# A change to a kernel

A Trainium2 kernel in Tile. Each change is traced through the code before it is run; then its result is given, and at the end why.

## The inputs

From the reference program:

~~~python
kernel_name = 'mk_flamingo_gated_d1_seqx_r4_651f52'
~~~

The reference program's inputs, by name, type and shape:

~~~text
x: float32 [8, 256, 512]
ctx_2048: float32 [8, 256, 512]
g_xattn: float32 [1]
g_ffn: float32 [1]
L0_xattn_encoding: float32 [2, 1, 1, 512, 16]
L0_xattn_Wq: float32 [256, 256]
L0_xattn_bq: float32 [256]
L0_xattn_Wk: float32 [256, 256]
L0_xattn_bk: float32 [256]
L0_xattn_Wv: float32 [256, 256]
L0_xattn_bv: float32 [256]
L0_xattn_Wm: float32 [256, 256]
L0_xattn_bm: float32 [256]
L0_ffn_gate_w: float32 [512, 8]
L0_ffn_w0: float32 [8, 512, 1024]
L0_ffn_w1: float32 [8, 512, 1024]
L0_ffn_wo: float32 [8, 1024, 512]
L0_ffn_decoder_segment_ids: int32 [4, 512]
L0_ffn_decoder_positions: int32 [4, 512]
~~~

## The kernel

This version passes the check below. Parts that the changes do not touch are left out, as marked.

~~~python
from contextlib import ExitStack
import concourse.bass as bass
import concourse.tile as tile
from concourse import mybir
from concourse.masks import make_identity
from concourse._compat import with_exitstack
FP = mybir.dt.float32
AF = mybir.ActivationFunctionType
ALU = mybir.AluOpType
AX = mybir.AxisListType
PSUM = bass.MemoryType.PSUM
P = 128
B, C, N = 8, 256, 512
H, HD = 16, 16
HG = P // HD
NG = H // HG
SLOT = 32
NS = P // SLOT
CC = C // P
NCH = N // P
UNITS = 2 * NG
E, M = 8, 1024
DC = N // P
MC = M // P
NT = B * CC
TOK = B * C
EPS = 1e-5
CAP = 544
HALF = CAP // 2
CT = CAP // P
AHEAD, EARLY, LATE = 6, 432, 160
CAPS = [EARLY + LATE] + [CAP] * (E - 1)
ROWS = -(-max(c + -(-(TOK - c) // P) * P for c in CAPS) // P) * P
ROW = N + 1 + E
NOBODY = 1 << 20
I32 = mybir.dt.int32
SGN, MASK, BQ, BQ2, BK, BK2, BM, GATES, REV, NCOLS = 0, 1, 9, 11, 13, 15, 17, 19, 21, 29
NOVER = -(-(TOK - CAP) // P)
@with_exitstack
def gated_cross_attention_moe(
# ... lines 41 to 52 left out
    cols: bass.AP,
    gate_w: bass.AP,
    w0: bass.AP,
    w1: bass.AP,
    wo: bass.AP,
    out: bass.AP,
):
    nc = tc.nc
    const = ctx.enter_context(tc.tile_pool(name="const", bufs=1))
    keep = ctx.enter_context(tc.tile_pool(name="keep", bufs=1))
    xres = {}
    taken = keep.tile([P, E], FP, tag="taken", name="taken")
    all_tiles = [P, E, NOVER]
    there = keep.tile(all_tiles, FP, tag="there", name="there")
    lefts = keep.tile(all_tiles, FP, tag="lefts", name="lefts")
    n_over = keep.tile([P, 1], FP, tag="n_over", name="n_over")
    n_over_i = keep.tile([P, 1], I32, tag="n_over_i", name="n_over_i")
    ident = const.tile([P, P], FP, tag="ident", name="ident")
    make_identity(nc, ident)
    neg_half = const.tile([P, CC], FP, tag="neg_half", name="neg_half")
    nc.gpsimd.memset(neg_half, -0.5)
    col = const.tile([P, NCOLS], FP, tag="col", name="col")
    tg = const.tile([P, 2], FP, tag="tg", name="tg")
    tbm = const.tile([P, CC], FP, tag="tbm", name="tbm")
    gw = const.tile([P, DC, E], FP, tag="gw", name="gw")
    rev_w = col[:, REV : REV + E].unsqueeze(1).to_broadcast([P, CC, E])
    def steps(name, n, first, step, down=0):
        whole = const.tile([P, n], I32, tag=f"{name}_i", name=f"{name}_i")
        nc.gpsimd.iota(whole, [[step, n]], base=first, channel_multiplier=down)
        t = const.tile([P, n], FP, tag=name, name=name)
        nc.gpsimd.tensor_copy(t, whole)
        return t, whole
    base = steps("base", E, 0, ROWS)[0]
    over = const.tile([P, E, NOVER], FP, tag="over", name="over")
    step = steps("step", NOVER, 0, P)[0]
    for e in range(E):
        nc.gpsimd.tensor_scalar(over[:, e, :], step, float(e * ROWS + CAPS[e]), None, ALU.add)
    ahead = steps("ahead", E * NOVER, E * NOVER, -1)[0]
    experts = steps("experts", E, 0, 1)[0]
    row = steps("row", 1, 0, 0, 1)[0]
    number = steps("number", NT, 0, P, 1)[1]
    before = const.tile([P, P], FP, tag="before", name="before")
    nc.gpsimd.memset(before, 1.0)
    nc.gpsimd.affine_select(before, before, [[1, P]], ALU.is_gt, 0.0, base=0, channel_multiplier=-1)
    ones = const.tile([P, P], FP, tag="ones", name="ones")
    nc.gpsimd.memset(ones, 1.0)
    nc.gpsimd.tensor_copy(taken, base)
    spare = const.tile([P, 2, NS], FP, tag="spare", name="spare")
    nc.gpsimd.memset(spare, 0.0)
    for par in range(2):
        nc.gpsimd.affine_select(
            spare[:, par, :],
            spare[:, par, :],
            [[-SLOT, NS]],
            ALU.not_equal,
            1.0,
            base=-HD * (1 - par),
            channel_multiplier=1,
        )
    spare_col = const.tile([P, 2], FP, tag="spare_col", name="spare_col")
    nc.vector.tensor_reduce(spare_col, spare, AX.X, ALU.add)
    half_col = const.tile([P, 2], FP, tag="half_col", name="half_col")
    dram = ctx.enter_context(tc.tile_pool(name="dram", bufs=1, space=bass.MemoryType.DRAM))
    rows = dram.tile([E * ROWS, ROW], FP, tag="rows", name="rows")
    out_rows = out.rearrange("b c n -> (b c) n")
    class Norm:
        def __init__(self, pool, part, srcs):
            self.srcs = srcs
            self.mv = pool.tile([P, CC, 2], FP, tag="mv" + part, name="mv")
            self.st = [pool.tile([P, 6], FP, tag=f"st{part}{c}", name="st") for c in range(CC)]
            self.rstd = pool.tile([P, CC], FP, tag="rstd" + part, name="rstd")
            self.less = pool.tile([P, CC], FP, tag="less" + part, name="less")
            self.bias = pool.tile([P, CC], FP, tag="bias" + part, name="bias")
        def stats(self, c):
            nc.vector.bn_stats(self.st[c], self.srcs[c])
            nc.vector.bn_aggr(self.mv[:, c, :], self.st[c])
        def scales(self):
            nc.gpsimd.tensor_scalar(self.rstd, self.mv[:, :, 1], EPS, None, ALU.add)
            nc.gpsimd.tensor_tensor(self.rstd, self.rstd, neg_half, ALU.pow)
            nc.gpsimd.tensor_scalar(self.less, self.mv[:, :, 0], -1.0, None, ALU.mult)
            nc.gpsimd.tensor_tensor(self.bias, self.less, self.rstd, ALU.mult)
        def apply(self, eng, dst, c):
            less, rstd, bias = (t[:, c : c + 1] for t in (self.less, self.rstd, self.bias))
            if eng is nc.scalar:
                eng.activation(dst, self.srcs[c], AF.Identity, bias=bias, scale=rstd)
            else:
                eng.tensor_scalar(dst, self.srcs[c], less, rstd, ALU.add, ALU.mult)
    w_even = ctx.enter_context(tc.tile_pool(name="w_even", bufs=1))
    def load_matrix(pool, name, src, e):
        t = pool.tile([P, src.shape[1], src.shape[3]], FP, tag=name, name=name)
        nc.sync.dma_start(out=t, in_=src[bass.ds(e, 1)].rearrange("o c p m -> p (o c) m"))
        return t
    w0 = w0.rearrange("e (c p) m -> e c p m", p=P)
# ... lines 146 to 149 left out
    def matrices(e, pool):
        return tuple(load_matrix(pool, *m, e) for m in (("w0", w0), ("w1", w1), ("wo", wo)))
    def wait_for(ins, others, reason):
        for other in others:
            tc.add_manual_dep(
                ins,
                other.name,
                mybir.DependencyInfo(mybir.DependencyClass.Sync, mybir.DependencyReason.DATA),
                reason=reason,
            )
    def tiles_of(n_rows):
        return [(j, min(P, n_rows - j * P)) for j in range(-(-n_rows // P))]
    sent, groups = [], [0]
    class Rows:
        def __init__(self, pool, at, n_rows):
            self.n_rows, self.turned = n_rows, 0
            self.tiles = tiles_of(n_rows)
            self.xt = pool.tile([P, len(self.tiles), ROW], FP, tag="xt", name="xt")
            self.hT = pool.tile([P, DC, n_rows], FP, tag="hT", name="hT")
            for j, n in self.tiles:
                load = nc.sync.dma_start(
                    out=self.xt[:n, j, :], in_=rows[bass.ds(at + j * P, n), :]
                )
                wait_for(load.ins, scatters, "rows of every token")
            self.ids = [self.xt[:n, j, N : N + 1].bitcast(I32) for j, n in self.tiles]
        def turn(self, get, copy):
            if self.turned == len(self.tiles):
                return
            j, n = self.tiles[self.turned]
            self.turned += 1
            pt = get()
            for d in range(DC):
                nc.tensor.transpose(
                    pt[:, d * P : d * P + n], self.xt[:n, j, d * P : (d + 1) * P], ident[:n, :n]
# ... lines 184 to 187 left out
            )
        def turn_all(self, get, copy):
            while self.turned < len(self.tiles):
                self.turn(get, copy)
        def weights(self, e):
            return self.xt[:, :, N + 1 + e : N + 2 + e]
        def residuals(self, ys):
            self.ys = ys
            for y, at in zip(ys, self.ids):
                gather = nc.gpsimd.indirect_dma_start(
                    out=y[: at.shape[0], :],
                    out_offset=None,
                    in_=out_rows,
                    in_offset=bass.IndirectOffsetOnAxis(ap=at, axis=0),
                    bounds_check=TOK - 1,
                    oob_is_err=False,
                )
                wait_for(gather.ins, sent, "sums of the experts so far")
        def hidden(self, wg, wu, pool, sg_pool, blocks, get, later):
            self.act = pool.tile([P, MC, self.n_rows], FP, tag="act", name="act")
# ... lines 208 to 223 left out
        def gate(self, sg_pool, gu, mc, lo, step):
            sg = sg_pool.tile([P, step], FP, tag="sg", name="sg")
            nc.scalar.activation(sg, gu[0][:, :step], AF.Silu)
            nc.vector.tensor_tensor(
                self.act[:, mc, lo : lo + step], sg, gu[1][:, :step], ALU.mult
            )
        def project(self, wout, wt, get):
# ... lines 231 to 233 left out
            for j, n in self.tiles[-1:] + self.tiles[:-1]:
# ... lines 235 to 237 left out
                for mc in range(MC):
# ... lines 239 to 246 left out
                    if mc < MC - 1:
                        yield
                for i in range(parts):
                    part = y[:n, i * w : (i + 1) * w]
                    nc.vector.scalar_tensor_tensor(
# ... lines 252 to 257 left out
                    )
                scatter = nc.gpsimd.indirect_dma_start(
                    out=out_rows,
                    out_offset=bass.IndirectOffsetOnAxis(ap=self.ids[j], axis=0),
# ... lines 262 to 270 left out
    def at_once(fn, *args):
        fn(*args)
    with ExitStack() as fill:
        att, prep, ps_att = ExitStack(), ExitStack(), ExitStack()
        xp = att.enter_context(tc.tile_pool(name="att_x", bufs=3))
        wp = att.enter_context(tc.tile_pool(name="att_w", bufs=1))
        p1 = att.enter_context(tc.tile_pool(name="att_1", bufs=1))
        p2 = att.enter_context(tc.tile_pool(name="att_2", bufs=2))
        p4 = att.enter_context(tc.tile_pool(name="att_4", bufs=4))
        r1 = prep.enter_context(tc.tile_pool(name="prep_1", bufs=1, side="right"))
        r2 = prep.enter_context(tc.tile_pool(name="prep_2", bufs=2, side="right"))
        r4 = prep.enter_context(tc.tile_pool(name="prep_4", bufs=4, side="right"))
        ps_s = fill.enter_context(tc.tile_pool(name="ps_s", bufs=3, space=PSUM, side="right"))
        ps_1 = ps_att.enter_context(tc.tile_pool(name="ps_1", bufs=1, space=PSUM))
        nobody = wp.tile([P, ROW], FP, tag="nobody", name="nobody")
        nc.gpsimd.memset(nobody, 0.0)
        nc.gpsimd.memset(nobody[:, N : N + 1].bitcast(I32), NOBODY)
        vones = [
            wp.tile([P, NCH, H, 2 * HD], FP, tag=f"vones{i}", name=f"vones{i}") for i in range(2)
        ]
        for t in vones:
            nc.gpsimd.memset(t[:, :, :, HD:], 1.0)
        nms = [wp.tile([P, NCH, P], FP, tag=f"nm{par}", name=f"nm{par}") for par in range(2)]
        for t in nms:
            nc.gpsimd.memset(t, 0.0)
        def clear(e):
            at, rest = e * ROWS, CAPS[e] - CT * P
            nc.sync.dma_start(
                out=rows[at : at + CT * P, :].rearrange("(r p) c -> p r c", p=P),
                in_=nobody.unsqueeze(1).to_broadcast([P, CT, ROW]),
            )
            nc.sync.dma_start(out=rows[at + CT * P : at + CAPS[e], :], in_=nobody[:rest, :])
        def load_x(b):
            for c in range(CC):
                t = xp.tile([P, N], FP, tag=f"x{c}", name=f"x{b}_{c}")
                nc.sync.dma_start(out=t, in_=x[b, c * P : (c + 1) * P, :])
                xres[b * CC + c] = t
        def load_ctx(b):
            t = r2.tile([P, CC, N], FP, tag="ctx", name=f"ctx{b}")
            nc.sync.dma_start(out=t, in_=kv[b].rearrange("(c p) n -> p c n", p=P))
            return t
        def weight(name, src, shape, pool=r1):
            t = pool.tile(shape, FP, tag=name, name=name)
            nc.sync.dma_start(out=t, in_=src)
            return t
        def square(name, src, pool=r1):
            return weight(name, src.rearrange("(c p) o -> p c o", p=P), [P, CC, C], pool)
        ctxs = {}
        ctxs[0] = load_ctx(0)
        wk_s = square("wk", wk)
        load_x(0)
        nc.sync.dma_start(out=col, in_=cols)
        wq_s = square("wq", wq)
        f = weight("f", enc.rearrange("f p n -> p f n"), [P, 2, N])
        wv_s = square("wv", wv)
        bv_s = weight("bv", bv.rearrange("(g p) -> p g", p=P), [P, CC])
        wm_s = square("wm", wm, wp)
        nc.sync.dma_start(out=gw, in_=gate_w.rearrange("(c p) e -> p c e", p=P))
        nc.scalar.activation(tg, col[:, GATES : GATES + 2], AF.Tanh)
        nc.vector.tensor_scalar(f[:, 1, :], f[:, 1, :], col[:, SGN : SGN + 1], None, ALU.mult)
        for par in range(2):
            nc.vector.tensor_reduce(
                half_col[:, par : par + 1], col[:, MASK + par : MASK + HG : 2], AX.X, ALU.add
            )
        nc.vector.tensor_scalar(half_col, half_col, float(HD**0.5), None, ALU.mult)
        whole = slice(0, N)
        halves = slice(0, N // 2), slice(N // 2, N)
        banks = []
        def bank():
            if not banks:
                banks.append(ps_1.tile([P, N], FP, tag="m", name="m"))
            return banks[0]
        def run(todo):
            products = [t for t in todo if t[0] in matmuls]
            banks.clear()
            later = [fn(*args) for fn, args in sorted(products, key=lambda t: t[0] is not attend)]
            for fn in later:
                if fn:
                    fn()
            for fn, args in todo:
                if fn not in matmuls:
                    fn(*args)
        def full(fn, *args):
            run([(fn, (*args, h)) for h in range(2)])
        def alone(fn, *args):
            run([(fn, args)])
        def constant_bias():
            ps = bank()
            for c in range(CC):
                for g in range(NG):
                    nc.tensor.matmul(
                        ps[:, c : c + 1],
                        lhsT=wm_s[:, g, c * P : (c + 1) * P],
# ... lines 364 to 366 left out
                    )
            def later():
                nc.vector.tensor_tensor(tbm, ps[:, :CC], col[:, BM : BM + CC], ALU.add)
                nc.vector.tensor_scalar(tbm, tbm, tg[:, 0:1], None, ALU.mult)
            return later
        xns, straight, turned, qs, ks, keys = {}, {}, {}, {}, {}, {}
        qas, es, avs_, outs, ats, pays, logit = {}, {}, {}, {}, {}, {}, {}
        norms = {}
        def query_stats(b, c):
            if c == 0:
                norms[b] = Norm(p2, "q", [xres[b * CC + c2] for c2 in range(CC)])
            norms[b].stats(c)
        def query_norm(b):
            xns[b] = r1.tile([P, CC, N], FP, tag="xn", name=f"xn{b}")
            norms[b].scales()
            for c in range(CC):
                norms[b].apply(nc.gpsimd if b else nc.scalar, xns[b][:, c, :], c)
        def loads(b):
            load_x(b)
            ctxs[b] = load_ctx(b)
        def turn(b, name, g, cols):
            src, w, bias = (xns[b], wq_s, BQ) if name == "q" else (ctxs[b], wk_s, BK)
            ps = bank()[:, : cols.stop - cols.start]
            for c in range(CC):
                nc.tensor.matmul(
                    ps,
                    lhsT=w[:, c, g * P : (g + 1) * P],
# ... lines 394 to 397 left out
            def later():
                if cols.start == 0:
                    straight[b, name, g] = r4.tile([P, N], FP, tag="straight", name="straight")
                t = straight[b, name, g]
                nc.scalar.activation(
                    t[:, cols], ps, AF.Identity, bias=col[:, bias + g : bias + g + 1]
                )
                if cols.stop == N:
                    swapped = r4.tile([P, N], FP, tag="swapped", name="swapped")
                    for i in range(2):
                        nc.sync.dma_start(out=swapped[i::2, :], in_=t[1 - i :: 2, :])
                    turned[b, name, g] = swapped
            return later
        def rotate(b, name, g):
            eng = nc.vector if (b, name, g) == (0, "k", 0) else nc.gpsimd
            t, swapped = straight.pop((b, name, g)), turned.pop((b, name, g))
            a = r1.tile([P, N], FP, tag=f"a{name}", name="a")
            eng.tensor_tensor(a, t, f[:, 0, :], ALU.mult)
            eng.tensor_tensor(swapped, swapped, f[:, 1, :], ALU.mult)
            if name == "q":
                qs[b, g] = p1.tile([P, N], FP, tag=f"q{g}", name="q")
# ... lines 419 to 421 left out
            for par in range(2):
                t = p1.tile([P, N], FP, tag=f"k{g}{par}", name="k")
# ... lines 424 to 431 left out
                ks[UNITS * b + 2 * g + par] = t
        def values(b, mc, cols):
            ps = bank()[:, cols]
            for c in range(CC):
# ... lines 436 to 444 left out
            )
        def slot(j):
            return slice(j * SLOT, (j + 1) * SLOT)
        def spare_of(u):
            return HD * (1 - u % 2)
        def scores(u, i, jp):
            q, k = qs[u // UNITS, u // 2 % 2], ks[u]
            nm = nms[u % 2]
            ps = ps_s.tile([P, 2, N], FP, tag="s", name="s")
# ... lines 454 to 466 left out
        def turn_half(src, h, at=None):
            ps = bank()[:, halves[h if at is None else at]]
            for i in range(2):
                nc.tensor.transpose(ps[:, i * P : (i + 1) * P], src(2 * h + i), ident)
            return ps
        def lower(u, h):
            ps = turn_half(lambda i: nms[u % 2][:, i, :], h, 1)
            def later():
                if h == 0:
                    qas[u] = p2.tile([P, N], FP, tag="qa", name="qa")
                cols = halves[h]
                nc.vector.tensor_tensor(
                    qas[u][:, cols], ps, qs[u // UNITS, u // 2 % 2][:, cols], ALU.add
                )
            return later
        def exponentials(u, mc, jp):
            if (u, mc) not in es:
                es[u, mc] = p4.tile([P, NS, N], FP, tag="e", name="e")
            ps = ps_s.tile([P, 2, N], FP, tag="s", name="s")
            for j in range(2):
                sl = slot(2 * jp + j)
                nc.tensor.matmul(
# ... lines 489 to 491 left out
                    start=True,
                    stop=True,
                )
            nc.scalar.activation(
                es[u, mc][:, 2 * jp : 2 * jp + 2, :], ps, AF.Exp, scale=float(HD**-0.5)
            )
        def attend(u, mc):
            b, g, par = u // UNITS, u // 2 % 2, u % 2
            if mc == 0:
                avs_[u] = ps_1.tile([P, N], FP, tag="av", name="av")
            e = es.pop((u, mc))
            for j in range(NS):
                nc.tensor.matmul(
                    avs_[u][slot(j), :],
                    lhsT=vones[b % 2][:, mc, g * HG + 2 * j + par, :],
                    rhs=e[:, j, :],
# ... lines 508 to 512 left out
            def later():
                t = p1.tile([P, N], FP, tag="avs", name="avs")
                nc.scalar.copy(t, avs_[u])
                avs_[u] = t
            return later
        def normalise(u, h):
            b, g, par = u // UNITS, u // 2 % 2, u % 2
            ps = turn_half(lambda i: avs_[u][:, i * P : (i + 1) * P], h)
            def later():
                by = ps.rearrange("p (i j d) -> p i j d", i=NCH // 2, d=SLOT)
                rec = p2.tile([P, NCH // 2, NS], FP, tag="rec", name="rec")
                nc.vector.reciprocal(rec, by[:, :, :, HD])
                if par == 0 and h == 0:
                    outs[b, g] = p2.tile([P, NCH, NS, 2, HD], FP, tag="o", name="o")
                nc.vector.tensor_tensor(
                    outs[b, g][:, 2 * h : 2 * h + 2, :, par, :],
                    by[:, :, :, :HD],
                    rec.unsqueeze(3).to_broadcast([P, NCH // 2, NS, HD]),
                    ALU.mult,
                )
            return later
        def turn_back(b, g, h, other=False):
            ps = turn_half(
                lambda i: outs[b, g][:, i].rearrange("p j q d -> p (j q d)"), h, h ^ other
            )
            def later():
                if h == 0:
                    ats[b, g] = p1.tile([P, N], FP, tag=f"at{g}", name="at")
                nc.scalar.copy(ats[b, g][:, halves[h]], ps)
            return later
        merged = {}
        def merge(b, c, cols):
            x_t = xres[b * CC + c]
            ps = bank()[:, : cols.stop - cols.start]
            for g in range(NG):
                nc.tensor.matmul(
                    ps,
                    lhsT=wm_s[:, g, c * P : (c + 1) * P],
# ... lines 551 to 554 left out
            def later():
                if cols.start == 0:
                    merged[c] = p2.tile([P, N], FP, tag="mrg", name="mrg")
                t = merged[c]
                nc.scalar.activation(
                    t[:, cols], ps, AF.Identity, bias=tbm[:, c : c + 1], scale=tg[:, 0:1]
                )
                if cols.stop == N:
                    (nc.vector if b == B - 1 else nc.gpsimd).tensor_tensor(x_t, x_t, t, ALU.add)
                    nc.sync.dma_start(out=out[b, c * P : (c + 1) * P, :], in_=x_t)
            return later
        def token_stats(b, c):
            if c == 0:
                norms[b] = Norm(p2, "t", [xres.pop(b * CC + c2) for c2 in range(CC)])
            norms[b].stats(c)
            if c == CC - 1:
                norms[b].scales()
        def token_norm(b, c):
            if c == 0:
                pays[b] = p2.tile([P, CC, ROW], FP, tag="pay", name="pay")
            norms[b].apply(nc.scalar, pays[b][:, c, :N], c)
        hTs = {}
        def token_turn(b, c, h):
            ps = turn_half(lambda d: pays[b][:, c, d * P : (d + 1) * P], h)
            def later():
                if h == 0:
                    hTs[c] = p2.tile([P, DC, P], FP, tag="hT", name="hT")
                nc.scalar.copy(
                    hTs[c][:, 2 * h : 2 * h + 2, :], ps.rearrange("p (d t) -> p d t", d=DC // 2)
                )
            return later
        def small(name, shape, dtype=FP):
            return p2.tile(shape, dtype, tag=name, name=name)
        def wide(a):
            return a.unsqueeze(2).to_broadcast([P, CC, E])
        routes = {}
        def choose(b, c, at):
            lg = bank()[:, halves[at]][:, :E]
            hT = hTs.pop(c)
            for d in range(DC):
                nc.tensor.matmul(
                    lg,
                    lhsT=hT[:, d, :],
                    rhs=gw[:, d, :],
                    start=(d == 0),
                    stop=(d == DC - 1),
                )
            def later():
                if c == 0:
                    routes[b] = {"vals": small("logits", [P, CC, E])}
                nc.vector.tensor_copy(routes[b]["vals"][:, c, :], lg)
            return later
        def largest(b, k):
            r = routes[b]
            if k:
                rest = small("rest", [P, CC, E])
                nc.vector.scalar_tensor_tensor(
                    rest, r["hot0"], -3.0e38, r["vals"], ALU.mult, ALU.add
                )
                r["vals"] = rest
            m = small(f"m{k}", [P, CC])
            nc.vector.tensor_reduce(m, r["vals"], AX.X, ALU.max)
            eq = small(f"eq{k}", [P, CC, E])
            nc.vector.tensor_tensor(eq, r["vals"], wide(m), ALU.is_equal)
            r[f"m{k}"], r["eq"] = m, eq
        def first_of(b, k):
            r = routes[b]
            eq = r.pop("eq")
            nc.vector.tensor_tensor(eq, eq, rev_w, ALU.mult)
            at = small(f"at{k}", [P, CC])
            nc.vector.tensor_reduce(at, eq, AX.X, ALU.max)
            hot = small(f"hot{k}", [P, CC, E])
            nc.vector.tensor_tensor(hot, rev_w, wide(at), ALU.is_equal)
            r[f"hot{k}"] = hot
        def compare(b):
            r = routes[b]
            t = small("r", [P, CC])
            nc.vector.tensor_tensor(t, r["m1"], r["m0"], ALU.subtract)
            nc.scalar.activation(t, t, AF.Exp)
            both = small("both", [P, CC, E])
            nc.vector.tensor_tensor(both, r["hot0"], r["hot1"], ALU.add)
            r["r"], r["both"] = t, both
        def count(b):
            r = routes[b]
            cnt = bank()[:, halves[1]]
            for i, lhs in enumerate((before, ones)):
                nc.tensor.matmul(
                    cnt[:, i * CC * E : (i + 1) * CC * E],
                    lhsT=lhs,
                    rhs=r["both"].rearrange("p c e -> p (c e)"),
                    start=True,
                    stop=True,
                )
            def later():
                counts = small("counts", [P, 2 * CC, E])
                nc.vector.tensor_copy(
                    counts, cnt[:, : 2 * CC * E].rearrange("p (c e) -> p c e", e=E)
                )
                at = r["place"] = small("place", [P, CC, E])
                for c in range(CC):
                    nc.vector.tensor_tensor(at[:, c, :], counts[:, c, :], taken, ALU.add)
                    nc.vector.tensor_tensor(taken, counts[:, CC + c, :], taken, ALU.add)
            return later
        def shares(b):
            r = routes[b]
            t = r["r"]
            den = small("den", [P, CC])
            nc.vector.tensor_scalar(den, t, 1.0, None, ALU.add)
            nc.vector.reciprocal(den, den)
            nc.vector.tensor_scalar(den, den, tg[:, 1:2], None, ALU.mult)
            nc.vector.tensor_tensor(t, t, den, ALU.mult)
            r["den"] = den
        def weigh(b):
            r = routes[b]
            pay = r["pay"] = pays.pop(b)
            wts = small("wts", [P, CC, E])
            nc.vector.tensor_tensor(wts, r["hot0"], wide(r["den"]), ALU.mult)
            wts2 = small("wts2", [P, CC, E])
            nc.vector.tensor_tensor(wts2, r["hot1"], wide(r["r"]), ALU.mult)
            nc.vector.tensor_tensor(pay[:, :, N + 1 : ROW], wts, wts2, ALU.add)
            nc.gpsimd.tensor_copy(
                pay[:, :, N].bitcast(I32), number[:, b * CC : (b + 1) * CC]
            )
        def send(b, k):
            r = routes[b]
            hot, pay = r[f"hot{k}"], r["pay"]
            nc.vector.tensor_tensor(hot, hot, r["place"], ALU.mult)
            at = small(f"at_{k}", [P, CC])
            nc.vector.tensor_reduce(at, hot, AX.X, ALU.add)
            at_i = small(f"at_i{k}", [P, CC], I32)
            nc.vector.tensor_copy(at_i, at)
            for c in range(CC):
                ins = nc.gpsimd.indirect_dma_start(
                    out=rows,
                    out_offset=bass.IndirectOffsetOnAxis(ap=at_i[:, c : c + 1], axis=0),
                    in_=pay[:, c, :],
                    in_offset=None,
                    bounds_check=E * ROWS - 1,
                    oob_is_err=False,
                ).ins
                tc.declare_no_dep(ins, group="scatters", reason="rows differ")
                tc.add_to_no_dep_group("scatters", ins)
                scatters.append(ins)
        router = (
            (largest, 0), (first_of, 0), (largest, 1), (first_of, 1), (compare,),
            (count,), (shares,), (weigh,), (send, 0), (send, 1),
        )
        matmuls = (
            attend, turn, values, merge, lower, normalise, turn_back, token_turn, choose, count,
            constant_bias,
        )
        beside = {}
        def do(step, place, fn, *args):
            beside.setdefault((step, place), []).append((fn, args))
        per_batch = UNITS * NCH
        LAG = NCH + 1
        group_turns = ("k", 0), ("q", 0), ("k", 1), ("q", 1)
        for b in range(B):
            t = b * per_batch
            if b:
                do(t - 17, 1, loads, b)
                for c in range(CC):
                    do(t - 15, 1 + c, query_stats, b, c)
                do(t - 15, 2, query_norm, b)
                first = (-12, -10, -3, -1) if b == 1 else (-14, -12, -3, -1)
                for i, name_g in zip(first, group_turns):
                    for h, cols in enumerate(halves):
                        do(t + i + h, 2, turn, b, *name_g, cols)
                for i, name_g in zip((-4, -3, 4, 5), group_turns):
                    do(t + i, 2, rotate, b, *name_g)
            at = (2, 2, 3, 4) if b == 0 else (-8, -7, -6, 1) if b == 1 else (-10, -9, -8, 1)
            for mc, i in enumerate(at):
                if b:
                    do(t + i, 2, values, b, mc, halves[0])
                else:
                    do(i, 1 if mc == 3 else 2, values, b, mc, halves[mc == 1])
            for w in range(UNITS):
                u = UNITS * b + w
                s = t + w * NCH
                for mc in range(NCH):
                    do(s + LAG + 1 + mc, 1, attend, u, mc)
                for h in range(2):
                    do(s + NCH - 1 + h, 2 - h, lower, u, h)
                    if u + 1 < UNITS * B:
                        do(s + LAG + 5, 1 + h, normalise, u, h)
                        if w % 2:
                            last = h and (b, w) == (B - 2, UNITS - 1)
                            do(s + LAG + 6 + h - last, 1 + h, turn_back, b, w // 2, h, last)
            if b + 1 == B:
                break
            s = t + per_batch + LAG + 3
            if b + 2 == B:
                for c in range(CC):
                    do(s + c, 2, merge, b, c, whole)
                    do(s + 2, 1 + c, token_stats, b, c)
                    do(s + 3, 2, token_norm, b, c)
                    do(s + 4 + c, 2, full, token_turn, b, c)
                    do(s + 6, 1 + c, choose, b, c, 1 - c)
                at = "7.1 7.1 7.2 7.2 8.1 9.1 9.1 9.2 9.2 10.1"
            else:
                for c in range(CC):
                    for h, cols in enumerate(halves):
                        do(s + 1 + 2 * c + h, 2, merge, b, c, cols)
                        do(s + 9 + 2 * c + (c and h), 1 + h, token_turn, b, c, h)
                    do(s + 5, 1 + c, token_stats, b, c)
                    do(s + 7, 1 + c, token_norm, b, c)
                    do(s + 13, 1 + c, choose, b, c, c)
                at = "14.1 14.2 15.1 15.2 16.2 17.1 17.2 18.1 18.2 19.1"
                if b + 1 == AHEAD:
                    at = at[:-9] + "19.2 20.1"
            for i, (fn, *args) in zip(at.split(), router):
                do(s + int(i[:-2]), int(i[-1]), fn, b, *args)
        do(-5, 2, turn, 0, "k", 0, whole)
        for c in range(CC):
            do(-5, 2, query_stats, 0, c)
        do(-5, 2, query_norm, 0)
        do(-4, 2, turn, 0, "q", 0, whole)
        do(-3, 0, rotate, 0, "k", 0)
        do(-3, 0, rotate, 0, "q", 0)
        do(0, 2, turn, 0, "k", 1, whole)
        do(1, 2, turn, 0, "q", 1, whole)
        do(3, 2, rotate, 0, "k", 1)
        do(3, 2, rotate, 0, "q", 1)
        do(11, 2, constant_bias)
        for e in range(E):
            do(2 * e, 0, clear, e)
# ... lines 781 to 784 left out
        def start_early():
            prep.close()
            pool = fill.enter_context(tc.tile_pool(name="early", bufs=1, side="right"))
            early["pool"] = pool
            early["sg"] = fill.enter_context(tc.tile_pool(name="early_sg", bufs=2, side="right"))
            nc.vector.tensor_scalar(taken[:, 0:1], taken[:, 0:1], float(EARLY), None, ALU.max)
            early["rows"] = Rows(pool, 0, EARLY)
            early["y"] = [
                pool.tile([P, N], FP, tag=f"y{j}", name="y") for j, _ in early["rows"].tiles
            ]
        do(t + 4, 2, start_early)
        def turn_early():
            banks.clear()
            early["rows"].turn(bank, nc.scalar.copy)
        for at in ((t + 9, 1), (t + 9, 2), (t + 11, 1), (t + 11, 2)):
            do(*at, turn_early)
        held = []
        holding = [True]
        def later(fn, *args):
            held.append((fn, args))
            if not holding[0]:
                flush()
        def flush():
            while held:
                fn, args = held.pop(0)
                fn(*args)
        def pair():
            ps = ps_s.tile([P, 2, N], FP, tag="s", name="s")
            return ps[:, 0, :], ps[:, 1, :]
        def early_work():
            wg, wu, wout = firsts[0]
            r = early["rows"]
            yield from r.hidden(wg, wu, early["pool"], early["sg"], 1, pair, later)
            yield from r.project(wout, r.weights(0), lambda: pair()[0])
        def go(n):
            for _ in range(n):
                next(work, None)
        with tc.manual_schedule():
            for t in range(min(k[0] for k in beside), max(k[0] for k in beside) + 1):
                for place in range(3):
                    run(beside.pop((t, place), ()))
                    if place == 2:
                        continue
# ... lines 828 to 837 left out
            work = early_work()
            go(1)
            full(normalise, UNITS * B - 1)
            go(2)
            full(turn_back, b, NG - 1)
            go(1)
            alone(merge, b, 0, whole)
            go(1)
            alone(merge, b, 1, whole)
            for c in range(CC):
                token_stats(b, c)
            for c in range(CC):
                token_norm(b, c)
            go(7)
            full(token_turn, b, 0)
            go(1)
            full(token_turn, b, 1)
            go(1)
            run([(choose, (b, c, c)) for c in range(CC)])
            for fn, *args in router:
                if fn is count:
                    go(4)
                run([(fn, (b, *args))])
            holding[0] = False
            flush()
            att.close()
            ps_att.close()
            w_odd = ctx.enter_context(tc.tile_pool(name="w_odd", bufs=1, reuse_waits="tile"))
            nc.vector.tensor_tensor(
                lefts, taken.unsqueeze(2).to_broadcast(all_tiles), over, ALU.subtract
            )
            nc.vector.tensor_scalar(there, lefts, 0.0, None, ALU.is_gt)
            nc.vector.tensor_reduce(n_over, there, AX.XY, ALU.add)
            nc.vector.tensor_copy(n_over_i, n_over)
            go(14)
        loop_stack = ExitStack()
        loop_p = loop_stack.enter_context(tc.tile_pool(name="loop", bufs=1))
        ps_x = ctx.enter_context(tc.tile_pool(name="ps_x", bufs=2, space=PSUM))
        def get_x():
            return ps_x.tile([P, N], FP, tag="pt", name="pt")
        n_over_v = nc.values_load(n_over_i[0:1, 0:1], min_val=0, max_val=E * NOVER)
        with tc.For_i(0, n_over_v, 1):
            rank = loop_p.tile(all_tiles, FP, tag="rank", name="rank")
            nc.vector.tensor_tensor(rank, there, ahead.rearrange("p (e k) -> p e k", e=E), ALU.mult)
            best = loop_p.tile([P, 1], FP, tag="best", name="best")
            nc.vector.tensor_reduce(best, rank, AX.XY, ALU.max)
            nc.vector.tensor_scalar(rank, rank, best, None, ALU.is_equal)
            nc.vector.tensor_tensor(there, there, rank, ALU.subtract)
            def pick(name, values):
                picked = loop_p.tile(all_tiles, FP, tag="picked", name="picked")
                nc.vector.tensor_tensor(picked, rank, values, ALU.mult)
                t = loop_p.tile([P, 1], FP, tag=name, name=name)
                nc.vector.tensor_reduce(t, picked, AX.XY, ALU.add)
                return t
            n_left = pick("n_left", lefts)
            where = loop_p.tile([P, 2], I32, tag="where", name="where")
            nc.vector.tensor_copy(
                where[:, 0:1], pick("which", experts.unsqueeze(2).to_broadcast(all_tiles))
            )
            nc.vector.tensor_copy(where[:, 1:2], pick("start", over))
            e_v = nc.values_load(where[0:1, 0:1], min_val=0, max_val=E - 1)
            at_v = nc.values_load(where[0:1, 1:2], min_val=CAP, max_val=E * ROWS - P)
            hot = loop_p.tile([P, E], FP, tag="hot", name="hot")
            nc.vector.tensor_reduce(hot, rank, AX.X, ALU.add)
# ... lines 902 to 904 left out
            wt = loop_p.tile([P, 1, 1], FP, tag="wt", name="wt")
            nc.vector.tensor_tensor(hot, hot, r.xt[:, 0, N + 1 :], ALU.mult)
            nc.vector.tensor_reduce(wt, hot.unsqueeze(1), AX.X, ALU.add)
            valid = loop_p.tile([P, 1], FP, tag="valid", name="valid")
            nc.vector.tensor_tensor(valid, row, n_left, ALU.is_lt)
            number_f = loop_p.tile([P, 1], FP, tag="number_f", name="number_f")
            nc.vector.tensor_copy(number_f, r.ids[0])
# ... lines 912 to 916 left out
            r.ids = [loop_p.tile([P, 1], I32, tag="number_i", name="number_i")]
            nc.vector.tensor_copy(r.ids[0], number_f)
            y = loop_p.tile([P, N], FP, tag="y", name="y")
# ... lines 920 to 927 left out
        late_p = ctx.enter_context(tc.tile_pool(name="late", bufs=1, reuse_waits="tile"))
        fx = ctx.enter_context(tc.tile_pool(name="fx", bufs=2, reuse_waits="tile"))
        with tc.manual_schedule():
# ... lines 931 to 934 left out
            late = Rows(late_p, EARLY, LATE)
            following = Rows(fx, ROWS, CAP)
            for _ in work:
                pass
            late.turn_all(get_x, nc.vector.tensor_copy)
    actp = ctx.enter_context(tc.tile_pool(name="act", bufs=1))
    sgp = ctx.enter_context(tc.tile_pool(name="sg", bufs=3))
    yp = ctx.enter_context(tc.tile_pool(name="y", bufs=1))
    y_all = [yp.tile([P, N], FP, tag=f"y{i}", name=f"y{i}") for i in range(2 * (CT + 1))]
    for y in y_all:
        tc.keep_in_program_order(nc.vector.memset(y, 0.0))
    ps_gu = ctx.enter_context(tc.tile_pool(name="ps_gu", bufs=2, space=PSUM, side="right"))
    ps_o = ctx.enter_context(tc.tile_pool(name="ps_o", bufs=2, space=PSUM, side="right"))
    def some_ys(n):
        ys = [y_all.pop(0) for _ in range(n)]
        y_all.extend(ys)
        return ys
    def expert(ws_e, r, wt, blocks, after):
        wg, wu, wout = ws_e
        r.residuals(some_ys(len(r.tiles)))
        def gu():
            return [ps_gu.tile([P, N], FP, tag=name, name=name) for name in ("g", "u")]
# ... lines 957 to 959 left out
        for _ in r.project(wout, wt, lambda: ps_o.tile([P, N], FP, tag="po", name="po")):
# ... lines 961 to 972 left out
def kernel(**inputs):
# ... lines 974 to 978 left out
    def by_head(a):
        a = np.swapaxes(a.reshape(*a.shape[:-1], HD, H), -1, -2)
        return a.reshape(*a.shape[:-2], C), a[..., pair].reshape(*a.shape[:-2], C)
# ... lines 982 to 992 left out
    for at, v in ((BQ, bq), (BQ2, bq2), (BK, bk), (BK2, bk2)):
# ... lines 994 to 998 left out
    arrays = {
# ... lines 1000 to 1007 left out
        "enc": np.tile(enc, (1, HG, 1)),
# ... lines 1009 to 1017 left out
    for name, a in arrays.items():
        a = np.ascontiguousarray(a)
        sent[f"in_{name}"] = a
        args.append(
            nc.dram_tensor(
# ... lines 1023 to 1025 left out
    args.append(nc.dram_tensor("out_x", (B, C, N), FP, kind="ExternalOutput").ap())
# ... lines 1027 to 1031 left out
~~~

## The check

Each version is built for the chip and then run in the instruction-level simulator with its race detector on. The run must end, and the outputs must be finite and agree with the reference within bounds. A version can fail by a data race, a semaphore race, a deadlock, NaN or inf, wrong values, a read of memory that it has not written, or a refusal by the build. The simulator fills memory that was never written with NaN and refuses most reads of bytes that still belong to an earlier tile. Tile gives a tile its slot at its first write; tiles of one tag take their slots in the order in which the code first writes them, while other ready work may be reordered; a deadlock over slots is found when the kernel is built.

## Change 1, to the kernel above

~~~diff
--- before.py
+++ after.py
@@ -74,23 +74,39 @@
     col = const.tile([P, NCOLS], FP, tag="col", name="col")
     tg = const.tile([P, 2], FP, tag="tg", name="tg")
     tbm = const.tile([P, CC], FP, tag="tbm", name="tbm")
-    gw = const.tile([P, DC, E], FP, tag="gw", name="gw")
+    gw = const.tile([P, DC, SLOT], FP, tag="gw", name="gw")
+    nc.gpsimd.memset(gw, 0.0)
+    total = const.tile([P, E], FP, tag="total", name="total")
+    nc.gpsimd.memset(total, 0.0)
+    for i in range(NS):
+        nc.gpsimd.affine_select(
+            total,
+            total,
+            [[-1, E]],
+            ALU.not_equal,
+            1.0,
+            base=-i * SLOT,
+            channel_multiplier=1,
+        )
     rev_w = col[:, REV : REV + E].unsqueeze(1).to_broadcast([P, CC, E])
     def steps(name, n, first, step, down=0):
-        whole = const.tile([P, n], I32, tag=f"{name}_i", name=f"{name}_i")
+        tag, size = ("number", n) if name == "number" else ("whole", E * NOVER)
+        whole = const.tile([P, size], I32, tag=tag, name=f"{name}_i")[:, :n]
         nc.gpsimd.iota(whole, [[step, n]], base=first, channel_multiplier=down)
+        if name == "number":
+            return whole
         t = const.tile([P, n], FP, tag=name, name=name)
         nc.gpsimd.tensor_copy(t, whole)
-        return t, whole
-    base = steps("base", E, 0, ROWS)[0]
+        return t
+    base = steps("base", E, 0, ROWS)
     over = const.tile([P, E, NOVER], FP, tag="over", name="over")
-    step = steps("step", NOVER, 0, P)[0]
+    step = steps("step", NOVER, 0, P)
     for e in range(E):
         nc.gpsimd.tensor_scalar(over[:, e, :], step, float(e * ROWS + CAPS[e]), None, ALU.add)
-    ahead = steps("ahead", E * NOVER, E * NOVER, -1)[0]
-    experts = steps("experts", E, 0, 1)[0]
-    row = steps("row", 1, 0, 0, 1)[0]
-    number = steps("number", NT, 0, P, 1)[1]
+    ahead = steps("ahead", E * NOVER, E * NOVER, -1)
+    experts = steps("experts", E, 0, 1)
+    row = steps("row", 1, 0, 0, 1)
+    number = steps("number", NT, 0, P, 1)
     before = const.tile([P, P], FP, tag="before", name="before")
     nc.gpsimd.memset(before, 1.0)
     nc.gpsimd.affine_select(before, before, [[1, P]], ALU.is_gt, 0.0, base=0, channel_multiplier=-1)
@@ -325,7 +341,7 @@
         wv_s = square("wv", wv)
         bv_s = weight("bv", bv.rearrange("(g p) -> p g", p=P), [P, CC])
         wm_s = square("wm", wm, wp)
-        nc.sync.dma_start(out=gw, in_=gate_w.rearrange("(c p) e -> p c e", p=P))
+        nc.sync.dma_start(out=gw[:, :, :E], in_=gate_w.rearrange("(c p) e -> p c e", p=P))
         nc.scalar.activation(tg, col[:, GATES : GATES + 2], AF.Tanh)
         nc.vector.tensor_scalar(f[:, 1, :], f[:, 1, :], col[:, SGN : SGN + 1], None, ALU.mult)
         for par in range(2):
@@ -577,10 +593,11 @@
         def token_turn(b, c, h):
             ps = turn_half(lambda d: pays[b][:, c, d * P : (d + 1) * P], h)
             def later():
-                if h == 0:
-                    hTs[c] = p2.tile([P, DC, P], FP, tag="hT", name="hT")
+                if (c, h) == (0, 0):
+                    hTs[b] = p1.tile([P, DC, CC * P], FP, tag="hT", name="hT")
                 nc.scalar.copy(
-                    hTs[c][:, 2 * h : 2 * h + 2, :], ps.rearrange("p (d t) -> p d t", d=DC // 2)
+                    hTs[b][:, 2 * h : 2 * h + 2, c * P : (c + 1) * P],
+                    ps.rearrange("p (d t) -> p d t", d=DC // 2),
                 )
             return later
         def small(name, shape, dtype=FP):
@@ -588,21 +605,33 @@
         def wide(a):
             return a.unsqueeze(2).to_broadcast([P, CC, E])
         routes = {}
-        def choose(b, c, at):
-            lg = bank()[:, halves[at]][:, :E]
-            hT = hTs.pop(c)
+        def consider(b):
+            ps = bank()[:, halves[0]]
+            hT = hTs.pop(b)
             for d in range(DC):
                 nc.tensor.matmul(
-                    lg,
-                    lhsT=hT[:, d, :],
-                    rhs=gw[:, d, :],
-                    start=(d == 0),
-                    stop=(d == DC - 1),
+                    ps[slot(d), :], lhsT=gw[:, d, :], rhs=hT[:, d, :], start=True, stop=True
                 )
             def later():
-                if c == 0:
-                    routes[b] = {"vals": small("logits", [P, CC, E])}
-                nc.vector.tensor_copy(routes[b]["vals"][:, c, :], lg)
+                t = parts[b] = p2.tile([P, N], FP, tag="mrg", name="parts")
+                nc.scalar.copy(t[:, : CC * P], ps)
+            return later
+        parts = {}
+        def choose(b):
+            lg = bank()[:, halves[1]][:, : CC * E]
+            t = parts.pop(b)
+            for c in range(CC):
+                nc.tensor.matmul(
+                    lg[:, c * E : (c + 1) * E],
+                    lhsT=t[:, c * P : (c + 1) * P],
+                    rhs=total,
+                    start=True,
+                    stop=True,
+                )
+            def later():
+                t = small("logits", [P, CC, E])
+                routes[b] = {"vals": t}
+                nc.vector.tensor_copy(t, lg.rearrange("p (c e) -> p c e", e=E))
             return later
         def largest(b, k):
             r = routes[b]
@@ -700,8 +729,8 @@
             (count,), (shares,), (weigh,), (send, 0), (send, 1),
         )
         matmuls = (
-            attend, turn, values, merge, lower, normalise, turn_back, token_turn, choose, count,
-            constant_bias,
+            attend, turn, values, merge, lower, normalise, turn_back, token_turn, consider,
+            choose, count, constant_bias,
         )
         beside = {}
         def do(step, place, fn, *args):
@@ -749,7 +778,8 @@
                     do(s + 2, 1 + c, token_stats, b, c)
                     do(s + 3, 2, token_norm, b, c)
                     do(s + 4 + c, 2, full, token_turn, b, c)
-                    do(s + 6, 1 + c, choose, b, c, 1 - c)
+                do(s + 6, 1, consider, b)
+                do(s + 6, 2, choose, b)
                 at = "7.1 7.1 7.2 7.2 8.1 9.1 9.1 9.2 9.2 10.1"
             else:
                 for c in range(CC):
@@ -758,7 +788,8 @@
                         do(s + 9 + 2 * c + (c and h), 1 + h, token_turn, b, c, h)
                     do(s + 5, 1 + c, token_stats, b, c)
                     do(s + 7, 1 + c, token_norm, b, c)
-                    do(s + 13, 1 + c, choose, b, c, c)
+                do(s + 13, 1, consider, b)
+                do(s + 13, 2, choose, b)
                 at = "14.1 14.2 15.1 15.2 16.2 17.1 17.2 18.1 18.2 19.1"
                 if b + 1 == AHEAD:
                     at = at[:-9] + "19.2 20.1"
@@ -853,7 +884,9 @@
             go(1)
             full(token_turn, b, 1)
             go(1)
-            run([(choose, (b, c, c)) for c in range(CC)])
+            alone(consider, b)
+            go(1)
+            alone(choose, b)
             for fn, *args in router:
                 if fn is count:
                     go(4)
~~~

### Trace

1. Hunks in order.
   - Constants: `gw` becomes [P, DC, SLOT], zeroed by GpSimd. A new `total` [P, E] is built by memset and four `affine_select`s. `steps` shares one int tag `whole`, with `number` under its own tag, and returns one value instead of a pair.
   - Load: the DMA now writes `gw[:, :, :E]`.
   - `token_turn`: one `hTs[b]` of [P, 4, 256] in `p1`, instead of `hTs[c]` of [P, 4, 128] in `p2`.
   - `choose` is split. `consider` uses bank `m`, `halves[0]`, and copies to `parts` (tag `mrg`). The new `choose` uses bank `m`, `halves[1]`.
   - `matmuls` gains `consider`.
   - Schedule for b=6: (s+6, 1) `consider` and (s+6, 2) `choose`, replacing `choose` with `1 - c`.
   - Schedule for other batches: s+13, places 1 and 2.
   - Tail: `alone(consider, b)`, `go(1)`, `alone(choose, b)`.

2. Does `total` hold the right ones? The value tested is p - e - 32i. Where it equals 0, the fill of 1.0 is placed. So total[32i+e, e] = 1 for i=0..3 and e=0..7, and 0 elsewhere, because the memset came first. All of it is written by GpSimd before use.

3. Does sharing tag `whole` lose data? NOVER = ceil(1504/128) = 12, so the tile is 96 int32 wide. For `base`, iota writes [:, :8] and `tensor_copy` reads the same 8 into its own FP tile. `step` then takes the slot and writes 12, `ahead` writes 96, and `row` writes 1. Each integer tile has only its iota and its copy as accessors, and nothing reads it later. The one integer tile read later is `number`, whose tag is separate, and `weigh` still slices `number[:, b * CC : (b + 1) * CC]`, of 16 columns. All callers dropped their `[0]` or `[1]`. The local name `whole` does not touch the later `whole = slice(0, N)`.

4. Is padding in `gw` defined? `memset(gw, 0.0)` covers 4×32 columns, then the DMA overwrites columns 0..7 of each chunk. The two overlap, so Tile orders the DMA after the memset. The source is p, c, e and the destination is [128, 4, 8], with partitions in dim 0, so the access pattern is legal.

5. Is the split product right in isolation? For d=0, `ps[slot(0), :]` is partitions 0..31 and 256 columns, with lhsT [128, 32] and rhs [128, 256]. For d=3 it is partitions 96..127. The four outputs start at 0, 32, 64 and 96, one quadrant each. The Trainium skill's PSUM page says `first_mm` clears bits over the bank times the quadrants written, so each start=True stays in its own quadrant. The copy fills `t[:, :256]` on all 128 partitions. `choose` then forms, for token t and expert e, the sum over d of t[32d+e, t], which is the full logit. Both matmuls there are complete groups in disjoint columns (0..7 and 8..15), so clearing bits does no harm. The arithmetic closes.

6. Is `hTs[b]` written whole before `consider`? In the ordinary batches the turns go at (s+9, 1) for c0 h0, (s+9, 2) for c0 h1, (s+11, 1) for c1 h0 and (s+12, 2) for c1 h1. The creation at (0, 0) is first, and `consider` comes at s+13. The next batch's turns are at s+25, or at s+20 when it is b=6. One buffer suffices, and its bytes equal the former two of 2 KiB.

7. Does `parts` in tag `mrg` block? Two slots exist. Ordinary merges are at s+1..s+4 and their adds follow. `consider` is at s+13, `choose` reads at the next place, and the next merge is at s+16 or later. No wait points forward.

8. Who else uses the halves of bank `m` at the chosen places? `run` clears `banks` once and then calls every product before any `later`, so all products of one place share one tile, and each must own its columns until the reads.
   Constants: HG=8, NG=2, UNITS=4, NCH=4, per_batch=16, LAG=5, and s = t+24 for the router.

9. Ordinary batch: the place is t+37, offset 5 modulo 16. `normalise` runs at unit start +10, i.e. offsets 10, 14, 2, 6. `lower` is at offsets 3, 4, 7, 8, 11, 12, 15, 0, and `turn_back` at 15, 0, 7, 8. None falls on 5. A `turn` with i=-12 and h=1 falls on offset 5 at place 2, in columns of half 0, since `bank()[:, : cols.stop - cols.start]` begins at 0. `choose` is in half 1 there. Disjoint.

10. Batch 6: t=96, s=120, s+6=126. For b=7, t=112 and unit w=1 (u=29) starts at 116. Its `do(s + LAG + 5, 1 + h, normalise, u, h)` gives 116+10 = 126. Its guard `u + 1 < UNITS * B` is 30 < 32, true. So `normalise(29, 0)` is at (126, 1) and `normalise(29, 1)` at (126, 2). `turn_half` with `at=None` uses `halves[h]`: half 0 at place 1 and half 1 at place 2. `consider(6)` uses `halves[0]` at place 1, and `choose(6)` uses `halves[1]` at place 2. Both collide in full. The old `1 - c` gave half 1 at place 1 and half 0 at place 2, the free ones.

11. What order results? `do` for batch 6's router runs in the iteration b=6, before b=7 adds its units, and the sort only moves `attend` forward and is stable. So at (126, 1) `consider`'s four matmuls write columns 0..255. Then `normalise`'s two transposes write the same 256 columns on 128 partitions. Only then does `consider.later` run `nc.scalar.copy(t[:, : CC * P], ps)`. It reads transposed attention sums in place of partial logits. At (126, 2) `choose` writes columns 256..271, `normalise(29, 1)` overwrites 256..511, and `tensor_copy(t, lg...)` takes sixteen attention values as logits for both token groups.

12. Is it a race or a collision? All writers are TensorE in program order, and the readers access the same tile after them, so Tile orders each read behind the overwriting transposes. Full-array transposes use one row tiling, so no unordered pair appears. `normalise` itself reads its own later data and stays right.

13. Does it become NaN? The stolen values are finite attention sums. `largest` takes maxima, `compare` exponentiates m1 - m0, which is at most 0, and den is at least 1. Finite shares result, but the experts and weights of batch 6's 256 tokens follow unrelated numbers.

14. Remaining places. The tail runs `consider` and `choose` alone, each on a cleared bank, and the `go(1)` between them takes pairs from `ps_s`. SBUF growth in `const` is a few hundred bytes at most. `project`'s own use of `parts` is partly left out; its assignment is unseen and nothing rests on it.

15. Weighing: the only fault found is the double use of half 0 and half 1 at step 126, certain on every schedule since it is fixed by program order. Forecast: the build and the run end, with no NaN, and the outputs of batch 6 disagree with the reference.

Verdict before the run: it gives wrong values (chance of passing: 4 in 100).

### Result

The version produced NaN or inf.

~~~text
NonfiniteError: rows_142 has 60436 nan elements, 90.625%
~~~

## Trying a fix

Steps 10 and 11 found it. `rows_142` fits one 128 by 521 read of `rows`: 60436 is 116 rows, leaving 12 written. Misrouted tokens of batch 6 likely overfilled an expert, so the overflow loop read uncleared rows past its capacity. Each product needs its own `m` tile.

~~~diff
--- before.py
+++ after.py
@@ -779,6 +779,6 @@
                     do(s + 3, 2, token_norm, b, c)
                     do(s + 4 + c, 2, full, token_turn, b, c)
-                do(s + 6, 1, consider, b)
-                do(s + 6, 2, choose, b)
+                do(s + 6, 1, alone, consider, b)
+                do(s + 6, 2, alone, choose, b)
                 at = "7.1 7.1 7.2 7.2 8.1 9.1 9.1 9.2 9.2 10.1"
             else:
~~~

`run` calls `alone` only after the place's products and their `later` reads, and `alone` clears `banks`, so `consider` and `choose` each get a fresh `m` tile. The one-buffer tag adds waits, but only on accesses issued earlier. `choose` still precedes `largest` at step 127. Batch 6 then routes as before and the overflow should vanish. A fault hidden behind the NaN, such as in the tail's extra `go(1)`, remains the main risk. Chance of passing: 88 in 100.

The patched version passed the check.

The run confirms that the double use of the same columns of bank `m` at step 126 brought about the NaN; the patched version was not run on a chip. The patch cures the fault with more order than needed: `consider` and `choose` now wait for `normalise`'s reads, giving up that overlap. "Each product needs its own `m` tile" is too strong: disjoint halves suffice, as with the old `1 - c`. The overflow loop's load is a guess at left-out lines.

## Why change 1 failed

Rule, from `run` and `bank` in the code: products of one place share one `m` tile until every `later` of that place has read it, so each must own its columns. Before the change, `1 - c` gave `choose` the halves that `normalise` left free.

A chip would be harmed too: program order alone destroys the logits. What it would hold in the unwritten rows is not run.

The trace in hindsight. Steps 8, 10 and 11 hold and decide the case. Step 13 went wrong: "Finite shares result, but the experts and weights of batch 6's 256 tokens follow unrelated numbers." It stopped at the shares and assumed that a wrong expert costs only wrong values. It did not follow the changed counts into the buffer `rows`, and no step visited `clear` or the overflow loop.

The printed code shows most of the path: `clear` fills `CAPS[e]` rows from `nobody`, `over` starts right after them, `n_over` counts tiles with `lefts` above 0, and `Rows` loads tiles of up to 128 rows. A load of a whole, partly filled overflow tile, likely in the left-out lines of the loop, would read unwritten memory, which the simulator fills with NaN. Whether 256 misrouted tokens exceed a capacity depends on data, so NaN could be judged a serious candidate, not proved. Step 15's "with no NaN" was false.

To carry over. When products sharing one PSUM bank are moved to other places in a schedule, list the column halves of every product at each place, in the special-cased batch as well. When the damaged values choose addresses or counts, follow them to the memory those counts cause to be read.
